# A change to a kernel

A Trainium2 kernel in Tile for eight cores. Each change is traced through the code before it is run; then its result is given, and at the end why.

## The inputs

From the reference program:

~~~python
kernel_name = 'mk_adj_preln_d1_adj_r2_ddd8a1'
~~~

The reference program's inputs, by name, type and shape, before any split over the cores:

~~~text
x: bfloat16 [64, 128, 128]
adj: bfloat16 [64, 128, 128]
L0_gnn_w_se: bfloat16 [3, 128]
L0_gnn_b_se: bfloat16 [3]
L0_gnn_conv1_w: bfloat16 [128, 128, 1]
L0_gnn_bn1_g: bfloat16 [128]
L0_gnn_bn1_b: bfloat16 [128]
L0_gnn_bn1_m: bfloat16 [128]
L0_gnn_bn1_v: bfloat16 [128]
L0_gnn_conv2_w: bfloat16 [128, 128, 17]
L0_gnn_bn2_g: bfloat16 [128]
L0_gnn_bn2_b: bfloat16 [128]
L0_gnn_bn2_m: bfloat16 [128]
L0_gnn_bn2_v: bfloat16 [128]
L0_gnn_w_msg: bfloat16 [128, 128]
L0_gnn_b_msg: bfloat16 [128]
L0_gnn_w_ih: bfloat16 [384, 256]
L0_gnn_b_ih: bfloat16 [384]
L0_gnn_w_hh: bfloat16 [384, 128]
L0_gnn_b_hh: bfloat16 [384]
~~~

## The kernel

This version passes the check below.

~~~python
from contextlib import ExitStack
import concourse.bass as bass
import concourse.tile as tile
from concourse import mybir
from concourse.libnrt import PhysicalAddress
from concourse.replica_groups import get_dma_mask_from_physical, logical_to_physical_core_id
from concourse.masks import make_identity
BF = mybir.dt.bfloat16
F32 = mybir.dt.float32
AF = mybir.ActivationFunctionType
OP = mybir.AluOpType
ET = mybir.EngineType
EPS = 1e-5
NCORE = 8
G = 8
CH = 4
def input_shard_spec():
    s = ("core_a", "core_b", "hbm")
    return {"x": (s, None, None), "adj": (s, None, None)}
def kernel(tc, ins, outs):
    nc = tc.nc
    out = outs[0]
    p = "L0_gnn_"
    V, S, P, T = nc.vector, nc.scalar, nc.gpsimd, nc.tensor
    with tc.tile_pool(name="const", bufs=1) as cp, \
         tc.tile_pool(name="work", bufs=1) as wp, \
         tc.tile_pool(name="rot", bufs=5) as rp, \
         tc.tile_pool(name="ps", bufs=8, space=bass.MemoryType.PSUM) as pp, \
         ExitStack() as es:
        def ps(name, tag="ps", bufs=6):
            return pp.tile([128, 512], F32, tag=tag, bufs=bufs, name=name)
        def psb(name, tag="ps", bufs=6):
            return pp.tile([128, 1024], BF, tag=tag, bufs=bufs, name=name)
        wz = cp.tile([128, 512], BF, name="wz")
        epst = cp.tile([128, 1], F32, name="epst")
        junk = cp.tile([128, 2], F32, name="junk")
        V.memset(epst[:], EPS)
        V.memset(wz[:], 0.0)
        x_sb = wp.tile([128, CH, 2, 128], BF, name="x_sb")
        m_sb = wp.tile([128, CH, 2, 128], BF, name="m_sb")
        w2_sb = cp.tile([128, 128, 17], BF, name="w2_sb")
        w1_sb = cp.tile([128, 128], BF, name="w1_sb")
        wm_sb = cp.tile([128, 128], BF, name="wm_sb")
        wih_sb = cp.tile([128, 3, 256], BF, name="wih_sb")
        whh_sb = cp.tile([128, 3, 128], BF, name="whh_sb")
        wse_sb = cp.tile([3, 128], BF, name="wse_sb")
        bn = {(l, q): cp.tile([128, 1], BF, name=f"bn{l}{q}") for l in (1, 2) for q in "vgmb"}
        bih = cp.tile([128, 3], BF, name="bih")
        bhh = cp.tile([128, 3], BF, name="bhh")
        bmsg = cp.tile([128, 128], BF, name="bmsg")
        bse = cp.tile([128, 3], BF, name="bse")
        V.memset(bmsg[:], 0.0)
        iz = cp.tile([128, 128], BF, name="iz")
        ident = cp.tile([128, 128], BF, name="ident")
        V.memset(iz[:], 0.0)
        xv = ins["x"][:, :, :].rearrange("b n d -> (b n) d").rearrange("(c p j) d -> p c (j d)", c=CH, j=2)
        mv = ins["adj"][:, :, :].rearrange("b n d -> (b n) d").rearrange("(c p j) d -> p c (j d)", c=CH, j=2)
        col = lambda n: ins[p + n][:].rearrange("(k p) -> p k", p=128)
        def bnload(eng, l, q):
            eng.dma_start(out=bn[l, q][:], in_=col(f"bn{l}_{q}"))
        xf = x_sb[:].rearrange("p c j d -> p c (j d)")
        es.enter_context(tc.manual_schedule(engines={ET.PE, ET.Activation, ET.DVE, ET.Pool}))
        nc.sync.dma_start(out=xf[:, 0:2], in_=xv[:, 0:2])
        bnload(nc.scalar, 1, "v")
        bnload(nc.gpsimd, 1, "g")
        nc.sync.dma_start(out=w2_sb[:].rearrange("o c k -> o (c k)"), in_=ins[p + "conv2_w"][:, :, :].rearrange("o c k -> o (c k)"))
        S.activation(out=junk[:, 0:1], in_=epst[:], func=AF.Sqrt)
        nc.scalar.dma_start(out=w1_sb[:], in_=ins[p + "conv1_w"][:, :, :].rearrange("o c k -> o (c k)"))
        bnload(nc.gpsimd, 1, "m")
        nc.sync.dma_start(out=xf[:, 2:4], in_=xv[:, 2:4])
        bnload(nc.gpsimd, 1, "b")
        bnload(nc.scalar, 2, "v")
        bnload(nc.gpsimd, 2, "m")
        bnload(nc.scalar, 2, "g")
        bnload(nc.gpsimd, 2, "b")
        P.affine_select(out=ident[:], in_=iz[:], compare_op=OP.not_equal, fill=1.0, base=0, pattern=[[-1, 128]], channel_multiplier=1)
        nc.gpsimd.dma_start(out=bse[:], in_=ins[p + "b_se"][:].rearrange("(a d) -> a d", a=1).to_broadcast([128, 3]))
        nc.gpsimd.dma_start(out=bmsg[0:1, :], in_=ins[p + "b_msg"][:].rearrange("(a d) -> a d", a=1))
        nc.sync.dma_start(out=m_sb[:].rearrange("p c j d -> p c (j d)"), in_=mv)
        nc.sync.dma_start(out=wse_sb[:], in_=ins[p + "w_se"][:, :])
        nc.sync.dma_start(out=wm_sb[:], in_=ins[p + "w_msg"][:, :])
        nc.sync.dma_start(out=wih_sb[:], in_=ins[p + "w_ih"][:, :].rearrange("(k o) c -> o k c", o=128))
        nc.sync.dma_start(out=whh_sb[:], in_=ins[p + "w_hh"][:, :].rearrange("(k o) c -> o k c", o=128))
        nc.sync.dma_start(out=bih[:], in_=col("b_ih"))
        nc.sync.dma_start(out=bhh[:], in_=col("b_hh"))
        half = cp.tile([128, 128], BF, name="half")
        nhalf = cp.tile([128, 128], BF, name="nhalf")
        ones = cp.tile([128, 128], BF, name="ones")
        blk8 = cp.tile([128, G, 128], BF, name="blk8")
        lrT = wp.tile([128, 2, 128], BF, name="lrT")
        lnm = cp.tile([128, G, 16], BF, name="lnm")
        rnm = cp.tile([128, G, 16], BF, name="rnm")
        blk = cp.tile([128, G], BF, name="blk")
        bone = cp.tile([128, G], BF, name="bone")
        st = wp.tile([128, CH * 2, 6], F32, name="st")
        mv2 = wp.tile([128, CH * 2, 2], F32, name="mv2")
        sd = wp.tile([128, CH * 2], F32, name="sd")
        rstd = wp.tile([128, CH * 2], F32, name="rstd")
        nmr = wp.tile([128, CH * 2], F32, name="nmr")
        bsd = cp.tile([128, 2], F32, name="bsd")
        brs = cp.tile([128, 2], F32, name="brs")
        bsc = cp.tile([128, 2], F32, name="bsc")
        bsm = cp.tile([128, 2], F32, name="bsm")
        bbi = cp.tile([128, 2], F32, name="bbi")
        hrz = cp.tile([128, 2], F32, name="hrz")
        hrt = cp.tile([128, 2], F32, name="hrt")
        nb = cp.tile([128, 2], F32, name="nb")
        xn = wp.tile([128, CH, 2, 128], BF, name="xn")
        hT = wp.tile([128, 1024], BF, name="hT")
        h1 = wp.tile([128, 1024], BF, name="h1")
        xcT = wp.tile([128, 1024], BF, name="xcT")
        nmpT = wp.tile([128, 1024], BF, name="nmpT")
        wt = cp.tile([128, 11, 128], BF, name="wt")
        wseT = cp.tile([128, 3], BF, name="wseT")
        wE = cp.tile([128, 9, 128], BF, name="wE")
        wO = cp.tile([128, 10, 128], BF, name="wO")
        wD = cp.tile([128, 2, 9, 128], BF, name="wD")
        h1s = wp.tile([128, G, 64], BF, name="h1s")
        qb = wp.tile([128, 1024], BF, name="qb")
        hq = wp.tile([128, 1024], BF, name="hq")
        mT = wp.tile([128, G, 128], BF, name="mT")
        E = wp.tile([128, G, 128], BF, name="E")
        A = wp.tile([128, G, 128], BF, name="A")
        msg = wp.tile([128, G, 128], BF, name="msg")
        rT = wp.tile([128, G, 128], BF, name="rT")
        sq = wp.tile([128, G, 3], F32, name="sq")
        sqs = wp.tile([128, G], F32, name="sqs")
        V.memset(rnm[:], 0.0)
        V.memset(lnm[:], 0.0)
        V.memset(lnm[:, :, 3:5], -1.0)
        V.memset(rnm[:, :, 5:7], -1.0)
        V.memset(bone[:], 1.0)
        V.memset(ones[:], 0.0)
        V.memset(ones[0:1, :], 1.0)
        P.affine_select(out=bone[:], in_=bone[:], compare_op=OP.is_ge, fill=0.0, base=0, pattern=[[-16, G]], channel_multiplier=1)
        P.affine_select(out=blk[:], in_=bone[:], compare_op=OP.is_ge, fill=0.0, base=15, pattern=[[16, G]], channel_multiplier=-1)
        P.memset(wO[:, 0, :], 0.0)
        P.memset(wO[:, 9, :], 0.0)
        P.tensor_copy(out=blk8[:], in_=blk[:].unsqueeze(2).to_broadcast([128, G, 128]))
        def bst(i):
            V.bn_stats(out=st[:, i, :], in_=x_sb[:, i // 2, i % 2, :])
        def bag(i):
            V.bn_aggr(out=mv2[:, i, :], in_=st[:, i, :])
        def rs(a, b, part):
            sl = slice(a, b)
            if part == 0:
                S.activation(out=sd[:, sl], in_=mv2[:, sl, 1], func=AF.Sqrt, bias=epst[:], scale=1.0)
            elif part == 1:
                V.reciprocal(out=rstd[:, sl], in_=sd[:, sl])
            else:
                V.scalar_tensor_tensor(out=nmr[:, sl], in0=mv2[:, sl, 0], scalar=-1.0, in1=rstd[:, sl], op0=OP.mult, op1=OP.mult)
        def norm(i, eng):
            c, j = i // 2, i % 2
            if eng is V:
                V.tensor_scalar(out=xn[:, c, j, :], in0=x_sb[:, c, j, :], scalar1=mv2[:, i, 0:1],
                                scalar2=rstd[:, i:i + 1], op0=OP.subtract, op1=OP.mult)
            else:
                S.activation(out=xn[:, c, j, :], in_=x_sb[:, c, j, :], func=AF.Relu,
                             scale=rstd[:, i:i + 1], bias=nmr[:, i:i + 1])
        def xT(c):
            pt = psb(f"pxT{c}")
            ptv = pt[:, 0:256].rearrange("d (j q) -> d j q", j=2)
            for j in range(2):
                T.transpose(ptv[:, j, :], xn[:, c, j, :], ident[:])
            return ptv
        def xTev(c, ptv, eng):
            o = hT[:, c * 256:(c + 1) * 256].rearrange("d (q j) -> d q j", j=2)
            i = ptv.rearrange("d j q -> d q j")
            if eng is V:
                V.tensor_scalar(out=o, in0=i, scalar1=0.0, scalar2=None, op0=OP.max)
            else:
                S.activation(out=o, in_=i, func=AF.Relu)
        def conv1(c):
            pc = ps(f"pc1_{c}")
            T.matmul(pc[:, 0:256], wt[:, 0, :], hT[:, c * 256:(c + 1) * 256], start=True, stop=True)
            return pc
        def conv1ev(c, pc):
            S.activation(out=h1[:, c * 256:(c + 1) * 256].rearrange("c (g j n) -> c g j n", g=2, j=2),
                         in_=pc[:, 0:256].rearrange("c (g n j) -> c g j n", g=2, j=2), func=AF.Relu, scale=bsc[:, 0:1], bias=bbi[:, 0:1])
        def conv1b():
            pc = ps("pc1_23", tag="cv", bufs=2)
            T.matmul(pc[:], wt[:, 0, :], hT[:, 512:1024], start=True, stop=True)
            return pc
        def conv1bev(pc):
            S.activation(out=h1[:, 512:1024].rearrange("c (g j n) -> c g j n", g=4, j=2),
                         in_=pc[:].rearrange("c (g n j) -> c g j n", g=4, j=2), func=AF.Relu, scale=bsc[:, 0:1], bias=bbi[:, 0:1])
        def w2tr(pw, taps):
            for i, k in enumerate(taps):
                T.transpose(pw[:, i * 128:(i + 1) * 128], w2_sb[:, :, k], ident[:])
        pwz = ps("pwz", tag="cv", bufs=2)
        def warm(n, w=512):
            for t in range(n):
                T.matmul(pwz[:, 0:w], wz[:, 0:128], wz[:, 0:w], start=True, stop=True)
        def wev(dst, pw, n, eng):
            (V.tensor_copy if eng is V else S.copy)(out=dst, in_=pw[:, 0:n])
        h1v = h1[:].rearrange("c (g j n) -> c j g n", g=G, j=2)
        pc2 = {}
        PIECES = [(0, 0, 256), (1, 256, 256), (2, 512, 256), (3, 768, 128), (3, 896, 128)]
        def win(d):
            return max(0, -d), min(64, 64 - d)
        def yv(i):
            W = PIECES[i][2]
            return pc2[i][:, 0:W].rearrange("o (g n j) -> o j g n", j=2, n=64)
        def conv2d(a, b):
            if a == 0:
                pc2[0] = ps("pc2_0", tag="cv", bufs=2)
            y = yv(0)
            steps = [(k, None) for k in (4, 0, 1, 2, 3, 5, 6, 7)] + [(k, j) for k in range(8) for j in range(2)] + [(8, None)]
            for n in range(a, b):
                k, j = steps[n]
                if j is None:
                    lo, hi = win(k - 4)
                    T.matmul(y[:, :, :, lo:hi], wE[:, k, :], h1v[:, :, 0:2, lo + k - 4:hi + k - 4], start=(n == 0), stop=(n == len(steps) - 1))
                else:
                    d = k - 4 + j
                    lo, hi = win(d)
                    T.matmul(y[:, j, :, lo:hi], wO[:, k + 1, :], h1v[:, 1 - j, 0:2, lo + d:hi + d], start=False, stop=False)
        ORD = (4, 0, 1, 2, 3, 5, 6, 7, 8)
        p1 = {}
        def convsum(c):
            (P if c == 3 else V).tensor_tensor(out=h1s[:, 2 * c:2 * c + 2, :], in0=h1v[:, 0, 2 * c:2 * c + 2, :], in1=h1v[:, 1, 2 * c:2 * c + 2, :], op=OP.add)
        def convP(c):
            p1[c] = ps(f"p1_{c}") if c < 3 else ps(f"p1_{c}", tag="cv", bufs=2)
            pv = p1[c][:, 0:128].rearrange("o (g n) -> o g n", g=2)
            for k in ORD:
                lo, hi = win(k - 4)
                T.matmul(pv[:, :, lo:hi], wE[:, k, :], h1s[:, 2 * c:2 * c + 2, lo + k - 4:hi + k - 4], start=(k == 4), stop=(k == 8))
        def convq(c):
            sl = slice(c * 256, c * 256 + 256)
            S.activation(out=qb[:, sl].rearrange("o (n j) -> o n j", j=2), in_=p1[c][:, 0:128].unsqueeze(2).to_broadcast([128, 128, 2]),
                         func=AF.Identity, scale=bsc[:, 1:2], bias=bbi[:, 1:2])
        def convh(c):
            sl = slice(c * 256, c * 256 + 256)
            (P if c > 1 else V).tensor_tensor(out=hq[:, sl], in0=hT[:, sl], in1=qb[:, sl], op=OP.add)
        def convY(i, j):
            _, t0, W = PIECES[i]
            if j == 0:
                pc2[i] = ps(f"pc2_{i}", tag="cv", bufs=2)
            g0, gn = t0 // 128, W // 128
            for k in ORD:
                lo, hi = win(k - 4)
                T.matmul(yv(i)[:, j, :, lo:hi], wD[:, j, k, :], h1v[:, 1 - j, g0:g0 + gn, lo + k - 4:hi + k - 4], start=(k == 4), stop=(k == 8))
        xrt = {}
        def xr(i):
            _, t0, W = PIECES[i]
            xr = xrt[i] = rp.tile([128, 256], BF, name="xr")
            V.scalar_tensor_tensor(out=xr[:, 0:W], in0=pc2[i][:, 0:W], scalar=bsc[:, 1:2], in1=(hq if i else hT)[:, t0:t0 + W], op0=OP.mult, op1=OP.add)
        def xc(i):
            _, t0, W = PIECES[i]
            xr = xrt[i]
            if i:
                V.tensor_scalar(out=xcT[:, t0:t0 + W], in0=xr[:, 0:W], scalar1=0.0, scalar2=None, op0=OP.max)
            else:
                V.tensor_scalar(out=xcT[:, t0:t0 + W], in0=xr[:, 0:W], scalar1=bbi[:, 1:2], scalar2=0.0, op0=OP.add, op1=OP.max)
        def bnp(l, step):
            k = slice(l - 1, l)
            if step == 0:
                S.activation(out=bsd[:, k], in_=bn[l, "v"][:], func=AF.Sqrt, bias=epst[:], scale=1.0)
            elif step == 1:
                V.reciprocal(out=brs[:, k], in_=bsd[:, k])
            elif step == 2:
                V.tensor_tensor(out=bsc[:, k], in0=brs[:, k], in1=bn[l, "g"][:], op=OP.mult)
            elif step == 3:
                V.tensor_tensor(out=bsm[:, k], in0=bsc[:, k], in1=bn[l, "m"][:], op=OP.mult)
            else:
                V.tensor_tensor(out=bbi[:, k], in0=bn[l, "b"][:], in1=bsm[:, k], op=OP.subtract)
        warm(8)
        warm(1, 128)
        bst(0)
        bnp(1, 0)
        bst(1)
        bag(0)
        bst(2)
        bag(1)
        rs(0, 2, 0)
        bst(3)
        bag(2)
        rs(0, 2, 1)
        bag(3)
        rs(2, 4, 0)
        norm(0, V)
        norm(1, V)
        rs(2, 4, 1)
        bnp(1, 1)
        norm(2, V)
        bnp(1, 2)
        norm(3, V)
        t0 = xT(0)
        xTev(0, t0, S)
        pw1 = psb("pw1")
        T.transpose(pw1[:, 0:128], w1_sb[:], ident[:])
        pA = psb("pw2_a")
        w2tr(pA, range(0, 16, 2))
        bnp(1, 3)
        V.tensor_copy(out=wt[:, 0, :], in_=pw1[:, 0:128])
        bnp(1, 4)
        c0 = conv1(0)
        t1 = xT(1)
        pB0 = psb("pw2_b0")
        w2tr(pB0, range(1, 9, 2))
        pB1 = psb("pw2_b1")
        w2tr(pB1, [9, 11, 13, 15, 16])
        wev(wE[:, 0:8, :].rearrange("c k o -> c (k o)"), pA, 1024, V)
        conv1ev(0, c0)
        xTev(1, t1, S)
        bst(4)
        bst(5)
        bag(4)
        bst(6)
        bag(5)
        bst(7)
        bag(6)
        wev(wO[:, 1:5, :].rearrange("c k o -> c (k o)"), pB0, 512, S)
        V.tensor_copy(out=wO[:, 5:9, :].rearrange("c k o -> c (k o)"), in_=pB1[:, 0:512])
        bag(7)
        bnp(2, 0)
        rs(4, 8, 0)
        V.tensor_copy(out=wE[:, 8, :], in_=pB1[:, 512:640])
        for j in range(2):
            P.tensor_tensor(out=wD[:, j], in0=wO[:, 1 - j:10 - j, :], in1=wE[:], op=OP.subtract)
        bnp(2, 1)
        pmk = psb("pmk")
        pmv = pmk[:].rearrange("d (c j q) -> d c j q", c=CH, j=2)
        conv2d(0, 12)
        c1 = conv1(1)
        conv1ev(1, c1)
        for c in range(CH):
            for j in range(2):
                T.transpose(pmv[:, c, j, :], m_sb[:, c, j, :], ident[:])
        pwm = psb("pwm")
        T.transpose(pwm[:, 0:128], wm_sb[:], ident[:])
        T.transpose(pwm[:, 128:131], wse_sb[:], ident[0:3, 0:3])
        conv2d(12, 25)
        V.tensor_scalar(out=half[:], in0=ident[:], scalar1=0.5, scalar2=None, op0=OP.mult)
        V.tensor_scalar(out=nhalf[:], in0=ident[:], scalar1=-0.5, scalar2=None, op0=OP.mult)
        rs(4, 8, 1)
        rs(4, 8, 2)
        norm(4, V)
        norm(7, S)
        norm(5, V)
        norm(6, V)
        t2 = xT(2)
        t3 = xT(3)
        srcs = [w1_sb[:], wm_sb[:]] + [wih_sb[:, k, 0:128] for k in range(3)] + \
               [wih_sb[:, k, 128:256] for k in range(3)] + [whh_sb[:, k, :] for k in range(3)]
        def gatew(a, b):
            pw = psb(f"pwg{a}")
            for k in range(a, b):
                T.transpose(pw[:, (k - a) * 128:(k - a + 1) * 128], srcs[k], ident[:])
            return pw
        pg8 = gatew(8, 11)
        pg2 = gatew(2, 8)
        V.tensor_copy(out=wseT[:], in_=pwm[:, 128:131])
        convsum(1)
        bnp(2, 2)
        def mTev(c):
            o = mT[:, c * 2:c * 2 + 2, :].rearrange("m g n -> m (g n)").rearrange("m (q j) -> m q j", j=2)
            S.copy(out=o, in_=pmv[:, c].rearrange("m j q -> m q j"))
        for c in range(2):
            mTev(c)
        def mTev2():
            o = mT[:, 4:8, :].rearrange("m g n -> m (g n)").rearrange("m (c q j) -> m c j q", c=2, j=2)
            V.tensor_copy(out=o, in_=pmv[:, 2:4])
        xTev(2, t2, V)
        xTev(3, t3, S)
        S.activation(out=junk[:, 1:2], in_=epst[:], func=AF.Exp)
        V.tensor_copy(out=wt[:, 1, :], in_=pwm[:, 0:128])
        bnp(2, 3)
        wev(wt[:, 8:11, :].rearrange("c k o -> c (k o)"), pg8, 384, V)
        pse = ps("pse")
        psv = pse[:, 0:24].rearrange("m (g k) -> m g k", g=G)
        for g in range(G):
            T.matmul(psv[:, g, :], hT[:, g * 128:(g + 1) * 128], wseT[:], start=True, stop=True)
        c23 = conv1b()
        convP(1)
        sb = lnm[:, :, 0:3]
        V.tensor_tensor(out=sb, in0=psv, in1=bse[:].unsqueeze(1).to_broadcast([128, G, 3]), op=OP.add)
        bnp(2, 4)
        conv1bev(c23)
        V.tensor_tensor(out=sq[:], in0=sb, in1=sb, op=OP.mult)
        V.tensor_scalar(out=rnm[:, :, 0:3], in0=sb, scalar1=2.0, scalar2=None, op0=OP.mult)
        V.tensor_reduce(out=sqs[:], in_=sq[:], axis=mybir.AxisListType.X, op=OP.add)
        V.tensor_copy(out=rnm[:, :, 3], in_=sqs[:])
        V.tensor_copy(out=lnm[:, :, 5], in_=sqs[:])
        V.tensor_tensor(out=rnm[:, :, 4], in0=sqs[:], in1=rnm[:, :, 3], op=OP.subtract)
        V.tensor_tensor(out=lnm[:, :, 6], in0=sqs[:], in1=rnm[:, :, 3], op=OP.subtract)
        def message(h):
            pm = ps(f"pm{h}")
            T.matmul(pm[:], ones[:], bmsg[:].unsqueeze(1).to_broadcast([128, 4, 128]), start=True, stop=False)
            for g in range(4):
                T.matmul(pm[:, g * 128:(g + 1) * 128], hT[:, (h * 4 + g) * 128:(h * 4 + g + 1) * 128], wt[:, 1, :], start=False, stop=(g == 3))
            return pm
        def messageev(h, pm):
            S.activation(out=msg[:, h * 4:(h + 1) * 4, :].rearrange("m g d -> m (g d)"), in_=pm[:], func=AF.Relu)
        pm0 = message(0)
        wev(wt[:, 2:8, :].rearrange("c k o -> c (k o)"), pg2, 768, V)
        pl = psb("pl")
        T.transpose(pl[:, 0:128], lnm[:].rearrange("m g k -> m (g k)"), ident[:])
        T.transpose(pl[:, 128:256], rnm[:].rearrange("m g k -> m (g k)"), ident[:])
        pm1 = message(1)
        messageev(0, pm0)
        convq(1)
        messageev(1, pm1)
        convY(1, 0)
        V.tensor_copy(out=lrT[:].rearrange("r a n -> r (a n)"), in_=pl[:, 0:256])
        for h in range(2):
            V.tensor_tensor(out=rT[:, h * 4:h * 4 + 4, :], in0=lrT[:, 1:2, :].to_broadcast([128, 4, 128]),
                            in1=blk8[:, h * 4:h * 4 + 4, :], op=OP.mult)
        px = []
        for h in range(2):
            px.append(ps(f"px{h}"))
            T.matmul(px[h][:], lrT[:, 0, :], rT[:, h * 4:(h + 1) * 4, :].rearrange("r g n -> r (g n)"), start=True, stop=True)
        for h in range(2):
            S.activation(out=E[:, h * 4:(h + 1) * 4, :].rearrange("m g n -> m (g n)"), in_=px[h][:], func=AF.Exp)
        convsum(2)
        xr(0)
        convh(1)
        xc(0)
        def Aev(h):
            V.tensor_tensor(out=A[:, h * 4:h * 4 + 4, :], in0=mT[:, h * 4:h * 4 + 4, :], in1=E[:, h * 4:h * 4 + 4, :], op=OP.mult)
        convY(1, 1)
        convP(2)
        Aev(0)
        xr(1)
        mTev2()
        xc(1)
        Aev(1)
        P.tensor_tensor(out=hrt[:], in0=bih[:, 0:2], in1=bhh[:, 0:2], op=OP.add)
        P.tensor_copy(out=nb[:, 0:1], in_=bih[:, 2:3])
        P.tensor_copy(out=nb[:, 1:2], in_=bhh[:, 2:3])
        P.tensor_scalar(out=hrz[:], in0=hrt[:], scalar1=0.5, scalar2=None, op0=OP.mult)
        pn = {}
        def nmp(h):
            pn[h] = ps(f"pn{h}")
            for g in range(4):
                T.matmul(pn[h][:, g * 128:(g + 1) * 128], msg[:, h * 4 + g, :], A[:, h * 4 + g, :], start=True, stop=True)
        def nmpev(h):
            wev(nmpT[:, h * 512:(h + 1) * 512], pn[h], 512, S)
        ov = out[:, :, :].rearrange("b n d -> (b n) d").rearrange("(r c p j) d -> p c r (j d)", r=NCORE, c=CH, j=2)
        tot = sum(mask_to0(0, r)[1] for r in range(1, NCORE))
        own = [wp.tile([128, 256], BF, name=f"own{i}") for i in range(len(PIECES))]
        recv = [wp.tile([128, NCORE - 1, 256], BF, name=f"recv{i}") for i in range(len(PIECES))]
        cc = es.enter_context(tc.collective(replica_groups=[list(range(8))], shared_outs=[t[:] for t in recv], sems=len(PIECES)))
        L = {}
        TM = (3, 4)
        zw = {i: (rp.tile([128, 256], BF, name=f"zh{i}", bufs=1), rp.tile([128, 256], BF, name=f"w{i}", bufs=1)) for i in range(5)}
        nz = {i: rp.tile([128, 256], BF, name=f"nz{i}", bufs=1) for i in TM}
        for i in (3, 4):
            for t in zw[i] + (nz[i],):
                P.memset(t[:], 0.0)
        hb = wp.tile([128, 1024], BF, name="hb")
        phs = {}
        def ghid(h):
            ph = phs[h] = ps(f"ph{h}")
            T.matmul(ph[:], wt[:, 10, :], hT[:, h * 512:(h + 1) * 512], start=True, stop=True)
        def ghidev(h):
            ph = phs[h]
            S.activation(out=hb[:, h * 512:(h + 1) * 512], in_=ph[:], func=AF.Identity, bias=nb[:, 1:2])
        def geo(i):
            c, t0, W = PIECES[i]
            return c, W, slice(t0, t0 + W), slice(t0 - c * 256, t0 - c * 256 + W)
        def g_mm(i, q):
            c, W, sl, ol = geo(i)
            D = L.setdefault(i, {})
            if q == "R":
                for k in ("r", "z", "rg", "n", "zt"):
                    D[k] = rp.tile([128, 256], BF, name=k)
            pt = D["p" + q] = ps(f"p{q}{i}")
            if q == "N":
                T.matmul(pt[:, 0:W], wt[:, 4, :], xcT[:, sl], start=True, stop=False)
                if i in TM:
                    T.matmul(pt[:, 0:W], half[:], hb[:, sl], start=False, stop=False)
                T.matmul(pt[:, 0:W], wt[:, 7, :], nmpT[:, sl], start=False, stop=False)
            else:
                for k, (src, b) in enumerate(((hT, 8), (xcT, 2), (nmpT, 5))):
                    T.matmul(pt[:, 0:W], wt[:, b + (q == "Z"), :], src[:, sl], start=(k == 0), stop=(k == 2))
        def g_r(i):
            c, W, sl, ol = geo(i)
            S.activation(out=L[i]["r"][:, 0:W], in_=L[i]["pR"][:, 0:W], func=AF.Tanh, bias=hrz[:, 0:1], scale=0.5)
        def g_z(i):
            c, W, sl, ol = geo(i)
            S.activation(out=L[i]["z"][:, 0:W], in_=L[i]["pZ"][:, 0:W], func=AF.Tanh, bias=hrz[:, 1:2], scale=0.5)
        def g_rg(i):
            c, W, sl, ol = geo(i)
            if i in TM:
                V.tensor_tensor(out=L[i]["rg"][:, 0:W], in0=L[i]["r"][:, 0:W], in1=hb[:, sl], op=OP.mult)
                return
            V.scalar_tensor_tensor(out=L[i]["rg"][:, 0:W], in0=L[i]["r"][:, 0:W], scalar=1.0, in1=hb[:, sl], op0=OP.add, op1=OP.mult)
        def g_zh(i, eng):
            c, W, sl, ol = geo(i)
            z, zt, zh = L[i]["z"], L[i]["zt"], zw[i][0]
            if i in TM:
                V.tensor_tensor(out=zh[:, ol], in0=z[:, 0:W], in1=hT[:, sl], op=OP.mult)
            elif eng is P:
                P.tensor_tensor(out=zt[:, 0:W], in0=z[:, 0:W], in1=hT[:, sl], op=OP.mult)
                P.tensor_tensor(out=zh[:, ol], in0=zt[:, 0:W], in1=hT[:, sl], op=OP.add)
            else:
                V.scalar_tensor_tensor(out=zh[:, ol], in0=z[:, 0:W], scalar=1.0, in1=hT[:, sl], op0=OP.add, op1=OP.mult)
        def g_h(i):
            c, W, sl, ol = geo(i)
            T.matmul(L[i]["pN"][:, 0:W], half[:], L[i]["rg"][:, 0:W], start=False, stop=True)
        def nt(i):
            c, W, sl, ol = geo(i)
            return nz[i][:, ol] if i in TM else L[i]["n"][:, 0:W]
        def g_n(i):
            c, W, sl, ol = geo(i)
            S.activation(out=nt(i), in_=L[i]["pN"][:, 0:W], func=AF.Tanh, bias=nb[:, 0:1])
        def g_w(i):
            c, W, sl, ol = geo(i)
            if i in TM:
                V.tensor_tensor(out=zw[i][1][:, ol], in0=L[i]["z"][:, 0:W], in1=nt(i), op=OP.mult)
            else:
                V.scalar_tensor_tensor(out=zw[i][1][:, ol], in0=L[i]["z"][:, 0:W], scalar=1.0, in1=nt(i), op0=OP.subtract, op1=OP.mult)
        def g_o(i, xadd):
            c, W, sl, ol = geo(i)
            zh, w = zw[i]
            po = L[i]["po"] = ps(f"po{i}")
            par = lambda t, j: t.rearrange("d (q j) -> d q j", j=2)[:, :, j]
            if xadd:
                T.matmul(po[:, 0:256], ident[:], x_sb[:, c, :, :].rearrange("p j d -> p (j d)"), start=True, stop=False)
            terms = [(zh[:], half), (w[:], nhalf)]
            if i in TM:
                terms = [(hT[:, c * 256:c * 256 + 256], half), (zh[:], half), (nz[i][:], half), (w[:], nhalf)]
            for k, (t, f) in enumerate(terms):
                for j in range(2):
                    T.matmul(po[:, j * 128:(j + 1) * 128], par(t, j), f[:], start=(k == 0 and j == 0 and not xadd), stop=(k == len(terms) - 1 and j == 1), skip_group_check=not xadd)
        def g_own(i, eng):
            c, W, sl, ol = geo(i)
            pr = slice(ol.start // 2, ol.stop // 2)
            if eng is S:
                S.copy(out=own[i][pr, :], in_=L[i]["po"][pr, 0:256])
            else:
                V.tensor_tensor(out=own[i][pr, :], in0=L[i]["po"][pr, 0:256], in1=x_sb[pr, c, :, :].rearrange("p j d -> p (j d)"), op=OP.add)
        part = lambda i: slice((PIECES[i][1] - PIECES[i][0] * 256) // 2, (PIECES[i][1] - PIECES[i][0] * 256 + PIECES[i][2]) // 2)
        def send(ids, engines, owns=()):
            for arm in tc.SwitchCoreId(engines, n=128):
                rank = arm.logical % 8
                base = arm.logical - rank
                dst = logical_to_physical_core_id(base, arm.node_id_4)
                pa = PhysicalAddress.from_phys(dst, node_id=arm.node_id_4)
                assert pa.rid == arm.pa.rid
                mask = get_dma_mask_from_physical(arm.pa.phys, dst)
                if rank == 0 and 0 in ids:
                    cc.wait_entry_barrier(synchronizes=[t[:] for t in recv])
                for i in ids:
                    pr = part(i)
                    if rank == 0:
                        cc.wait_inc(cc.sems[i], tot, acquire=[recv[i][pr]])
                        nc.sync.dma_start(out=ov[pr, PIECES[i][0], 1:], in_=recv[i][pr])
                    else:
                        cc.remote_dma(recv[i][pr, rank - 1, :], own[i][pr, :], remote_sem=cc.sems[i],
                                      pid=pa.pnc, routing_id=pa.rid, dma_engine_mask=mask)
                if rank == 0:
                    for i in owns:
                        nc.scalar.dma_start(out=ov[part(i), PIECES[i][0], 0], in_=own[i][part(i), :])
        nmp(0)
        ghid(0)
        convY(2, 0)
        convq(2)
        nmpev(0)
        ghidev(0)
        convsum(3)
        convh(2)
        g_mm(0, 'R')
        g_mm(0, 'N')
        g_mm(0, 'Z')
        nmp(1)
        convY(2, 1)
        convP(3)
        g_mm(1, 'R')
        g_mm(1, 'N')
        g_mm(1, 'Z')
        g_r(0)
        g_z(0)
        nmpev(1)
        convq(3)
        g_r(1)
        g_rg(0)
        xr(2)
        xc(2)
        g_rg(1)
        g_zh(0, P)
        convh(3)
        g_h(0)
        ghid(1)
        convY(3, 0)
        convY(3, 1)
        convY(4, 0)
        convY(4, 1)
        g_mm(2, 'R')
        g_mm(2, 'N')
        g_mm(2, 'Z')
        g_n(0)
        g_z(1)
        ghidev(1)
        g_r(2)
        g_w(0)
        xr(3)
        xc(3)
        g_zh(1, P)
        g_o(0, False)
        g_h(1)
        g_mm(3, 'R')
        g_mm(3, 'N')
        g_mm(3, 'Z')
        g_n(1)
        g_z(2)
        g_r(3)
        g_own(0, V)
        xr(4)
        xc(4)
        g_rg(2)
        g_w(1)
        g_rg(3)
        send([0], [ET.Pool, ET.SP])
        g_zh(2, P)
        g_h(2)
        g_mm(4, 'R')
        g_mm(4, 'N')
        g_mm(4, 'Z')
        g_o(1, True)
        g_h(3)
        g_n(2)
        g_z(3)
        g_r(4)
        g_n(3)
        g_z(4)
        g_own(1, S)
        g_zh(3, V)
        g_w(2)
        g_rg(4)
        g_zh(4, V)
        g_o(2, False)
        g_h(4)
        g_n(4)
        g_own(2, V)
        g_w(3)
        g_w(4)
        g_o(3, True)
        g_o(4, True)
        g_own(3, S)
        g_own(4, S)
        send([1, 2, 3, 4], [ET.Pool, ET.SP, ET.Activation], owns=range(5))
def mask_to0(base, r):
    m = get_dma_mask_from_physical(logical_to_physical_core_id(base + r, 0), logical_to_physical_core_id(base, 0))
    return m, bin(m).count("1")
~~~

## The check

Each version is built for the chip and then run in the instruction-level simulator with its race detector on. The run must end, and the outputs must be finite and agree with the reference within bounds. A version can fail by a data race, a semaphore race, a deadlock, NaN or inf, wrong values, a read of memory that it has not written, or a refusal by the build. The simulator fills memory that was never written with NaN and refuses most reads of bytes that still belong to an earlier tile. Tile gives a tile its slot at its first write; tiles of one tag take their slots in the order in which the code first writes them, while other ready work may be reordered; a deadlock over slots is found when the kernel is built.

## Change 1, to the kernel above

~~~diff
--- before.py
+++ after.py
@@ -217,8 +217,8 @@
                     T.matmul(y[:, j, :, lo:hi], wO[:, k + 1, :], h1v[:, 1 - j, 0:2, lo + d:hi + d], start=False, stop=False)
         ORD = (4, 0, 1, 2, 3, 5, 6, 7, 8)
         p1 = {}
-        def convsum(c):
-            (P if c == 3 else V).tensor_tensor(out=h1s[:, 2 * c:2 * c + 2, :], in0=h1v[:, 0, 2 * c:2 * c + 2, :], in1=h1v[:, 1, 2 * c:2 * c + 2, :], op=OP.add)
+        def convsum(c, eng=V):
+            eng.tensor_tensor(out=h1s[:, 2 * c:2 * c + 2, :], in0=h1v[:, 0, 2 * c:2 * c + 2, :], in1=h1v[:, 1, 2 * c:2 * c + 2, :], op=OP.add)
         def convP(c):
             p1[c] = ps(f"p1_{c}") if c < 3 else ps(f"p1_{c}", tag="cv", bufs=2)
             pv = p1[c][:, 0:128].rearrange("o (g n) -> o g n", g=2)
@@ -229,9 +229,9 @@
             sl = slice(c * 256, c * 256 + 256)
             S.activation(out=qb[:, sl].rearrange("o (n j) -> o n j", j=2), in_=p1[c][:, 0:128].unsqueeze(2).to_broadcast([128, 128, 2]),
                          func=AF.Identity, scale=bsc[:, 1:2], bias=bbi[:, 1:2])
-        def convh(c):
+        def convh(c, eng=V):
             sl = slice(c * 256, c * 256 + 256)
-            (P if c > 1 else V).tensor_tensor(out=hq[:, sl], in0=hT[:, sl], in1=qb[:, sl], op=OP.add)
+            eng.tensor_tensor(out=hq[:, sl], in0=hT[:, sl], in1=qb[:, sl], op=OP.add)
         def convY(i, j):
             _, t0, W = PIECES[i]
             if j == 0:
@@ -434,15 +434,15 @@
             pn[h] = ps(f"pn{h}")
             for g in range(4):
                 T.matmul(pn[h][:, g * 128:(g + 1) * 128], msg[:, h * 4 + g, :], A[:, h * 4 + g, :], start=True, stop=True)
-        def nmpev(h):
-            wev(nmpT[:, h * 512:(h + 1) * 512], pn[h], 512, S)
+        def nmpev(h, eng):
+            wev(nmpT[:, h * 512:(h + 1) * 512], pn[h], 512, eng)
         ov = out[:, :, :].rearrange("b n d -> (b n) d").rearrange("(r c p j) d -> p c r (j d)", r=NCORE, c=CH, j=2)
         tot = sum(mask_to0(0, r)[1] for r in range(1, NCORE))
         own = [wp.tile([128, 256], BF, name=f"own{i}") for i in range(len(PIECES))]
         recv = [wp.tile([128, NCORE - 1, 256], BF, name=f"recv{i}") for i in range(len(PIECES))]
         cc = es.enter_context(tc.collective(replica_groups=[list(range(8))], shared_outs=[t[:] for t in recv], sems=len(PIECES)))
         L = {}
-        TM = (3, 4)
+        TM = (2, 3, 4)
         zw = {i: (rp.tile([128, 256], BF, name=f"zh{i}", bufs=1), rp.tile([128, 256], BF, name=f"w{i}", bufs=1)) for i in range(5)}
         nz = {i: rp.tile([128, 256], BF, name=f"nz{i}", bufs=1) for i in TM}
         for i in (3, 4):
@@ -490,7 +490,7 @@
             c, W, sl, ol = geo(i)
             z, zt, zh = L[i]["z"], L[i]["zt"], zw[i][0]
             if i in TM:
-                V.tensor_tensor(out=zh[:, ol], in0=z[:, 0:W], in1=hT[:, sl], op=OP.mult)
+                eng.tensor_tensor(out=zh[:, ol], in0=z[:, 0:W], in1=hT[:, sl], op=OP.mult)
             elif eng is P:
                 P.tensor_tensor(out=zt[:, 0:W], in0=z[:, 0:W], in1=hT[:, sl], op=OP.mult)
                 P.tensor_tensor(out=zh[:, ol], in0=zt[:, 0:W], in1=hT[:, sl], op=OP.add)
@@ -554,93 +554,93 @@
                     for i in owns:
                         nc.scalar.dma_start(out=ov[part(i), PIECES[i][0], 0], in_=own[i][part(i), :])
         nmp(0)
+        convq(2)
         ghid(0)
         convY(2, 0)
-        convq(2)
-        nmpev(0)
+        nmpev(0, S)
+        convh(2, P)
+        g_mm(0, 'R')
         ghidev(0)
-        convsum(3)
-        convh(2)
-        g_mm(0, 'R')
+        convsum(3, V)
+        ghid(1)
+        g_mm(0, 'Z')
+        g_r(0)
+        ghidev(1)
         g_mm(0, 'N')
-        g_mm(0, 'Z')
+        g_rg(0)
+        g_mm(1, 'R')
+        g_z(0)
+        g_h(0)
+        convY(2, 1)
+        g_r(1)
+        g_zh(0, P)
+        g_n(0)
+        g_mm(1, 'Z')
+        g_rg(1)
         nmp(1)
-        convY(2, 1)
+        xr(2)
+        g_z(1)
         convP(3)
-        g_mm(1, 'R')
+        g_w(0)
+        nmpev(1, S)
+        xc(2)
+        g_o(0, False)
+        g_zh(1, V)
+        convq(3)
         g_mm(1, 'N')
-        g_mm(1, 'Z')
-        g_r(0)
-        g_z(0)
-        nmpev(1)
-        convq(3)
-        g_r(1)
-        g_rg(0)
-        xr(2)
-        xc(2)
-        g_rg(1)
-        g_zh(0, P)
-        convh(3)
-        g_h(0)
-        ghid(1)
+        g_own(0, V)
+        g_h(1)
         convY(3, 0)
+        g_n(1)
+        convY(4, 0)
+        send([0], [ET.Pool, ET.SP])
+        convh(3, P)
         convY(3, 1)
-        convY(4, 0)
+        g_w(1)
+        g_mm(2, 'R')
+        xr(3)
+        g_o(1, False)
         convY(4, 1)
-        g_mm(2, 'R')
+        g_r(2)
+        xc(3)
+        g_own(1, V)
+        g_mm(2, 'Z')
+        g_rg(2)
         g_mm(2, 'N')
-        g_mm(2, 'Z')
-        g_n(0)
-        g_z(1)
-        ghidev(1)
-        g_r(2)
-        g_w(0)
-        xr(3)
-        xc(3)
-        g_zh(1, P)
-        g_o(0, False)
-        g_h(1)
+        send([1, 2, 3, 4], [ET.Pool, ET.SP, ET.Activation], owns=range(5))
+        xr(4)
+        g_z(2)
+        g_h(2)
+        xc(4)
         g_mm(3, 'R')
+        g_mm(3, 'Z')
+        g_zh(2, V)
+        g_n(2)
+        g_mm(4, 'R')
+        g_r(3)
+        g_o(2, True)
+        g_w(2)
+        g_z(3)
+        g_rg(3)
+        g_r(4)
+        g_zh(3, P)
         g_mm(3, 'N')
-        g_mm(3, 'Z')
-        g_n(1)
-        g_z(2)
-        g_r(3)
-        g_own(0, V)
-        xr(4)
-        xc(4)
-        g_rg(2)
-        g_w(1)
-        g_rg(3)
-        send([0], [ET.Pool, ET.SP])
-        g_zh(2, P)
-        g_h(2)
-        g_mm(4, 'R')
+        g_h(3)
+        g_own(2, S)
+        g_rg(4)
+        g_mm(4, 'Z')
         g_mm(4, 'N')
-        g_mm(4, 'Z')
-        g_o(1, True)
-        g_h(3)
-        g_n(2)
-        g_z(3)
-        g_r(4)
         g_n(3)
+        g_h(4)
         g_z(4)
-        g_own(1, S)
-        g_zh(3, V)
-        g_w(2)
-        g_rg(4)
+        g_o(3, False)
+        g_w(3)
+        g_n(4)
         g_zh(4, V)
-        g_o(2, False)
-        g_h(4)
-        g_n(4)
-        g_own(2, V)
-        g_w(3)
+        g_o(4, False)
         g_w(4)
-        g_o(3, True)
-        g_o(4, True)
-        g_own(3, S)
-        g_own(4, S)
-        send([1, 2, 3, 4], [ET.Pool, ET.SP, ET.Activation], owns=range(5))
+        g_own(3, V)
+        g_own(4, V)
 def mask_to0(base, r):
     m = get_dma_mask_from_physical(logical_to_physical_core_id(base + r, 0), logical_to_physical_core_id(base, 0))
     return m, bin(m).count("1")
~~~

### Trace

1. The hunks, in order.
- `convsum(c, eng=V)`: the engine becomes an argument; touches `h1s`, `h1v`.
- `convh(c, eng=V)`: likewise; touches `hq`, `hT`, `qb`.
- `nmpev(h, eng)`: the engine becomes a required argument; touches `nmpT`, `pn`.
- `TM = (2, 3, 4)`: piece 2 takes the other gate form; adds tile `nz2`, touches `hb`, `zw[2]`, the `pN2` and `po2` groups.
- `g_zh`: in the `TM` arm `eng` replaces `V`.
- The closing sequence is reordered. It touches PSUM tags `ps` (6) and `cv` (2), all gate tiles, `own[0..4]`, and moves both `send` calls.

2. The helper calls. `convsum(1)` and `convsum(2)` use the default `V`, as before; `convsum(3, V)` moves from Pool to DVE. `convh(1)` keeps `V`; `convh(2, P)` and `convh(3, P)` name the engine that the old expression chose. All operands are SBUF bf16, so Pool is legal for them. Both `nmpev` calls pass `S`, a ScalarE copy from PSUM to SBUF. `g_zh(3, P)` multiplies `z` and `hT` into `zh`, all SBUF; the Trainium skill's PSUM page bars GpSimd only from PSUM. Nothing illegal here.

3. `TM` with 2. `PIECES[2] = (2, 512, 256)`, so `ol` is 0:256. The memsets still cover only `for i in (3, 4)`. Are `zh2`, `w2` or `nz2` read partly unwritten? `zh[:, ol]`, `zw[2][1][:, ol]` and `nt(2) = nz[2][:, ol]` each write all 256 columns, so `g_o(2, True)` reads full tiles. Pieces 3 and 4 fill 128 columns each and keep their memsets.

4. The algebra for piece 2. With z' = tanh(zpre/2), the output needs 0.5(h + z'h + n − z'n). The `TM` terms are `hT`·half, `zh`·half, `nz`·half, `w`·nhalf with `w = z*n`, which is that sum. For the candidate, 0.5(r'+1)hb is split into `half`·`hb` in `g_mm` and `half`·`rg` in `g_h`, with `rg = r*hb`. The `hb` read for piece 2 is 512:768, written by `ghidev(1)`, which stands well before `g_mm(2, 'N')`. The values agree.

5. The x term. `g_o(0, False)`, `g_o(1, False)`, `g_o(3, False)` and `g_o(4, False)` pair with `g_own(.., V)`, which adds `x_sb`. `g_o(2, True)` pairs with `g_own(2, S)`, a copy. x is added once in each case.

6. Tag `ps`, order of first writes from `pm0`: pm0, pl, pm1, px0, px1, p1_2, pn0, ph0, pR0, ph1, pZ0, pN0, pR1, pZ1, pn1, po0, pN1, pR2, po1, pZ2, pN2, pR3, pZ3, pR4, po2, pN3, pZ4, pN4, po3, po4. Does any tile need a slot whose last reader is written later? Taking each tile to need its sixth predecessor's slot, which is enough for this check:
- pn0 needs pm0, freed by `messageev(0, pm0)`; ph0 needs pl, pR0 needs pm1, both read earlier.
- ph1 and pZ0 need px0 and px1, read by the Exp pair.
- pN0 needs p1_2, read by `convq(2)`, now second in the sequence.
- pR1 needs pn0 (`nmpev(0, S)`), pZ1 needs ph0 (`ghidev(0)`), pn1 needs pR0 (`g_r(0)`).
- po0 needs ph1 (`ghidev(1)`), pN1 needs pZ0 (`g_z(0)`), pR2 needs pN0 (`g_n(0)`).
- po1 needs pR1, pZ2 needs pZ1, pN2 needs pn1, pR3 needs po0 (`g_own(0, V)`), pZ3 needs pN1 (`g_n(1)`).
- pR4 needs pR2, po2 needs po1 (`g_own(1, V)`), pN3 needs pZ2, pZ4 needs pN2 (`g_n(2)`), pN4 needs pR3, po3 needs pZ3, po4 needs pR4.
Every reader precedes its claimant, so there is no cycle in this tag.

7. Tag `cv`: pc2_1, pc2_2, p1_3, pc2_3, pc2_4. p1_3 needs pc2_1, read by `xr(1)`. pc2_3 needs pc2_2, read by `xr(2)`, before `convY(3, 0)`. pc2_4 needs p1_3, read by `convq(3)`, before `convY(4, 0)`. Clear.

8. Producers before consumers in the gates. Piece 0: `g_mm(0, 'R')`, `g_r(0)`, `g_rg(0)`, `g_h(0)`, `g_n(0)`, `g_w(0)`, `g_o(0, False)`; `g_zh(0, P)` follows `g_z(0)`. `L[0]` is made by the `R` call, which comes first for every piece. `g_mm(1, ..)` reads `nmpT` 256:512, from `nmpev(0, S)`; `g_mm(2, 'R')` reads 512:768, from `nmpev(1, S)`. `xc(2)`, `xc(3)` and `xc(4)` precede `g_mm(2)`, `g_mm(3)` and `g_mm(4)`. `convh(3, P)` precedes `xr(3)`. All in order.

9. The sends. `send([0], ...)` comes after `g_own(0, V)`, so `own[0]` is written before it is read. The second call now stands here:
`g_mm(2, 'N')`
`send([1, 2, 3, 4], [ET.Pool, ET.SP, ET.Activation], owns=range(5))`
`xr(4)`
Are `own[1]` to `own[4]` written by then? `own[1]` is, by `g_own(1, V)` a few lines above. `g_own(2, S)` comes after `g_h(3)`, and `g_own(3, V)` and `g_own(4, V)` are the last two lines. At the send, `g_h(2)`, `g_n(2)` and `g_o(2, True)` are still to come, and no gate of pieces 3 and 4 has started.

10. Could another line write these tiles earlier? `own = [wp.tile(...)]` only names them; the `P.memset` loop covers `zw` and `nz`, not `own`. The only writers are the two arms of `g_own`. In the send, each rank r > 0 runs `cc.remote_dma(recv[i][pr, rank - 1, :], own[i][pr, :], ...)` for i = 1, 2, 3, 4. For i = 1 it reads finished data. For i = 2 it reads 128 partitions of `own[2]` that nothing has written; for i = 3, partitions 0:64 of `own[3]`; for i = 4, partitions 64:128 of `own[4]`. On rank 0, `nc.scalar.dma_start(out=ov[part(i), PIECES[i][0], 0], in_=own[i][part(i), :])` reads the same unwritten parts locally.

11. Might tracked dependencies put the send behind the later writes? Dependencies are drawn from the history of accesses in the order traced. With the read traced first, the later `g_own` is a write after a read and must wait for the send; it cannot supply it. Pool and Activation are also under `manual_schedule`, and their streams hold the send ahead of `g_zh(3, P)` and of `g_n(2)` on ScalarE. No reordering rescues the data, on any schedule.

12. Semaphores. Rank 0 waits `cc.wait_inc(cc.sems[i], tot, ...)` per piece on its own semaphore, and the increments still come from the remote DMAs; those counts are unchanged. Neither a semaphore race nor a hang follows from this part. How the build handles a tile read before its first write, and hence before it has a slot, is not shown; a refusal or a stuck allocation at that point is the alternative.

13. Weighing. The slots, algebra and operands hold. The certain fault is the early second send, which reads `own[2]`, `own[3]` and `own[4]` before their first write on every core. If memory is simulated there, the bytes are unwritten and NaN-filled, or belong to no live tile. The forecast is a read of never-written memory, with a build-time stop (refusal or deadlock) or NaN in the output as lesser readings of the same fault.

Verdict before the run: it reads memory that it has not written, or goes out of bounds (chance of passing: 2 in 100).

### Result

The version read memory that it had not written, or went out of bounds.

~~~text
concourse.bass_interp.WorkerFailure: Worker process crashed during simulation: 2 (exit code 1), 8 (exit code 1)
Worker 2 raised RuntimeError: Attempt to read data for sbuf tensor own2_480 (id: 77) accessed memory that's uninitialized
(The other workers' errors are in this exception's `raised`, and on stderr.)
~~~

## Trying a fix

Steps 9 and 10 found it: `own2_480` on worker 2 is `own[2]`, sent before `g_own(2, S)`. The send must follow every `g_own`. The same slip: `g_o(2, True)`, `g_o(3, False)` and `g_o(4, False)` read `w` tiles before their `g_w`; each `g_w` must come first.

~~~diff
--- before.py
+++ after.py
@@ -608,5 +608,4 @@
         g_rg(2)
         g_mm(2, 'N')
-        send([1, 2, 3, 4], [ET.Pool, ET.SP, ET.Activation], owns=range(5))
         xr(4)
         g_z(2)
@@ -619,6 +618,6 @@
         g_mm(4, 'R')
         g_r(3)
+        g_w(2)
         g_o(2, True)
-        g_w(2)
         g_z(3)
         g_rg(3)
@@ -634,12 +633,13 @@
         g_h(4)
         g_z(4)
+        g_w(3)
         g_o(3, False)
-        g_w(3)
         g_n(4)
         g_zh(4, V)
+        g_w(4)
         g_o(4, False)
-        g_w(4)
         g_own(3, V)
         g_own(4, V)
+        send([1, 2, 3, 4], [ET.Pool, ET.SP, ET.Activation], owns=range(5))
 def mask_to0(base, r):
     m = get_dma_mask_from_physical(logical_to_physical_core_id(base + r, 0), logical_to_physical_core_id(base, 0))
~~~

Every `own` tile is now written before its send, and `w2`, `w3` and `w4` hold their products when `g_o` reads them. Moving `g_w` past `g_o` leaves the order within DVE and TensorE alone, and the PSUM first-write order is unchanged, so no slot cycle appears. Transfer sizes and semaphore counts stay the same. The remaining risk is another misplaced producer, or a rounding bound now that piece 2 uses the other gate form. Chance of passing: 88 in 100.

The patched version passed the check.

The diff has three hunks and makes four moves. The run confirms the four moves only together, and the patched version was not run on a chip. The message names `own2_480` for worker 2 only; the error of worker 8 is not printed. The send of a piece need only follow that piece's own `g_own`; the single call must follow them all because it sends pieces 1 to 4 together. The patch cures both faults. No run tested the three `g_w` moves alone, and no message reported the fault that they mend. It gives up the early send of piece 1. By the printed order, piece 1 could be sent by a separate call after `g_own(1, V)`; that is untested here.

## Why change 1 failed

A read takes its data from the writes traced above it; a later write only waits for the read. Change 1 put the second send above the writers of `own[2]`, `own[3]` and `own[4]`. In the original kernel the second send stood after `g_own(4, S)`, and each `g_w` stood above its `g_o`. A chip's output would be wrong too: the code would send whatever bytes lay in the unwritten `own` tiles to `recv` and then to `out`.

The trace in hindsight. The forecast was right, and steps 9 to 11 decided it.

Step 3 is false where it says "so `g_o(2, True)` reads full tiles": `g_o(2, True)` stands just before `g_w(2)`, so `w2` is wholly unwritten then.

Step 8 is false in "All in order": it followed `g_w` for piece 0 only. `g_o(3, False)` precedes `g_w(3)` and `g_o(4, False)` precedes `g_w(4)`, so both read the zeros of the memset. Step 13 inherits the two errors where it says that the operands hold. The patched version mends all three places and passed, though no run shows what they would have done alone.

The slot counts of steps 6 and 7 recount correctly. The doubt left open in step 12 is settled: the build accepted the kernel and the simulator stopped it. Step 12 is loose where it says that rank 0 waits: `cc.wait_inc` itself holds no engine here, and the later read of `recv[i][pr]` waits for the count. Step 11 rested partly on how `manual_schedule` keeps order, which is not printed.

To carry over. When a send or a matmul stage is moved in a hand-ordered sequence, check for every index it handles that the last writer of each source tile, here `own[i]` and `w`, stands above it; checking piece 0 alone does not cover the others.
